# A change to a kernel

A Trainium2 kernel in raw Bass. Each change is traced through the code before it is run; then its result is given, and at the end why.

## The inputs

From the reference program:

~~~python
kernel_name = 'mk_decoder_postln_d1_seqx_r8_cbb2b7'
~~~

The reference program's inputs, by name, type and shape:

~~~text
x: float32 [32, 128, 128]
ctx_1024: float32 [32, 128, 128]
mask_Bx1xSxS2_bk1: bool [32, 1, 128, 128]
L0_attn_w_in: float32 [812, 128]
L0_attn_w_out: float32 [128, 256]
L0_attn_dt_bias: float32 [4]
L0_attn_D: float32 [4]
L0_xattn_Wq: float32 [128, 128]
L0_xattn_bq: float32 [128]
L0_xattn_Wk: float32 [128, 128]
L0_xattn_bk: float32 [128]
L0_xattn_Wv: float32 [128, 128]
L0_xattn_bv: float32 [128]
L0_xattn_Wo: float32 [128, 128]
L0_xattn_bo: float32 [128]
L0_ffn_gate_w: float32 [16, 128]
L0_ffn_gate_bias: float32 [16]
L0_ffn_Wg: float32 [16, 64, 128]
L0_ffn_Wu: float32 [16, 64, 128]
L0_ffn_Wd: float32 [16, 128, 64]
L0_ffn_Ws_g: float32 [128, 128]
L0_ffn_Ws_u: float32 [128, 128]
L0_ffn_Ws_d: float32 [128, 128]
~~~

## The kernel

This version passes the check below. Parts that the changes do not touch are left out, as marked.

~~~python
from contextlib import ExitStack
import concourse.bass as bass
from concourse import mybir
F32 = mybir.dt.float32
F32R = mybir.dt.float32r
BF16 = mybir.dt.bfloat16
U8 = mybir.dt.uint8
ALU = mybir.AluOpType
ACT = mybir.ActivationFunctionType
AX_X = mybir.AxisListType.X
P = 128
NSEQ = 32
GS = 4
NG = NSEQ // GS
GT = GS * P
D_INNER = 256
HEADS = 4
HD = D_INNER // HEADS
ROT = 32
PLAIN = P - ROT
SMALL = 3 * HEADS + ROT
# ... lines 22 to 24 left out
ROUND = 12582912.0
TWO_PI = 6.283185
# ... lines 27 to 38 left out
class Sem:
    def __init__(self, ctx, nc, name, n=1, by=1):
        self.sem = ctx.enter_context(nc.semaphore(name))
        self.n, self.by = n, by
    def prime(self, eng):
        eng.sem_inc(self.sem, 2 * self.n * self.by)
    def at(self, g, k=0):
        return (g * self.n + (2 * self.n + k + 1)) * self.by
class DmaSem:
    def __init__(self, ctx, nc, name, dmas=1):
        self.sem = [ctx.enter_context(nc.semaphore(f"{name}{k}")) for k in range(2)]
        self.step = 16 * dmas
    def prime(self, eng):
        for s in self.sem:
            eng.sem_inc(s, self.step)
    def at(self, g, par):
        return g * (self.step // 2) + self.step * (4 - par) // 2
# ... lines 56 to 61 left out
def bc(ap, shape):
    return ap.to_broadcast(shape)
def residual_dve(dve, g, bank, other, normed, done, passed, res, stats, mv, times=1.0):
    dve.wait_ge(normed.sem, normed.at(g - 1, 3))
    dve.scalar_tensor_tensor(res[:, :, :], other, times, bank[:, :].rearrange("p (b d) -> p b d", b=GS), ALU.mult, ALU.add)\
# ... lines 67 to 71 left out
    dve.sem_inc(passed, 1)
    for b in range(GS):
        dve.bn_aggr(mv[:, b, :], stats[:, b, :]).then_inc(done.sem, 1)
def normalise_pool(pool, g, res_ready, done, res, mv, rstd, norm_c, out, out_free=None):
    pool.wait_ge(res_ready.sem, res_ready.at(g, 2 * GS))
    pool.tensor_tensor(rstd[:, :], mv[:, :, 1], norm_c[:, 0, :], ALU.add).then_inc(done.sem, 1)
    pool.tensor_tensor(res[:, :, :], res[:, :, :], bc(mv[:, :, 0:1], [P, GS, P]), ALU.subtract).then_inc(done.sem, 1)
# ... lines 79 to 83 left out
    pool.tensor_tensor(out, res[:, :, :], bc(rstd[:, :, None], [P, GS, P]), ALU.mult).then_inc(done.sem, 1)
# ... lines 85 to 88 left out
def projection_tensors(ctx, nc, t):
    def sb(name, shape, dt=F32):
        return ctx.enter_context(nc.sbuf_tensor(name, shape, dt))
    def sem(name, n=1):
        return Sem(ctx, nc, name, n)
# ... lines 94 to 96 left out
    a.cin = sb("cin", [P, 2, GT])
    a.c_hl, a.xT_hl = sb("c_hl", [P, 2, GT], F32R), sb("xT_hl", [P, 2, GT], F32R)
    a.part = sb("q_part", [P, 3, GT], BF16), sb("k_part", [P, 3, GT], BF16)
    a.rest = sb("rest", [P, 2, GT])
    a.dram = [nc.dram_tensor(n, (2, NP, P, GT), BF16, kind="Internal").ap() for n in ("q_scratch", "k_scratch")]
# ... lines 102 to 108 left out
def inputs_hi(act, a, g, par, bank):
    act.wait_ge(a.d_c.sem[par], a.d_c.at(g, par))
    act.wait_ge(a.mm[1].sem, a.mm[1].at(g - 1))
    act.activation(a.c_hl[:, 0, :], a.cin[:, par, :], ACT.Copy).then_inc(a.a_c.sem, 1)
    act.wait_ge(a.p_x.sem, a.p_x.at(g))
    act.wait_ge(a.mm[0].sem, a.mm[0].at(g - 1))
    act.activation(a.xT_hl[:, 0, :], bank[:, :], ACT.Copy).then_inc(a.a_x.sem, 1)
def inputs_lo(dve, a, g, par, bank):
    dve.wait_ge(a.a_c.sem, a.a_c.at(g))
    dve.tensor_tensor(a.c_hl[:, 1, :], a.cin[:, par, :], a.c_hl[:, 0, :].bitcast(F32), ALU.subtract).then_inc(a.v_c.sem, 1)
    dve.wait_ge(a.a_x.sem, a.a_x.at(g))
    dve.tensor_tensor(a.xT_hl[:, 1, :], bank[:, :], a.xT_hl[:, 0, :].bitcast(F32), ALU.subtract).then_inc(a.v_x.sem, 1)
def parts_act(act, a, g, par, which, bank):
    act.wait_ge(a.mm[which].sem, a.mm[which].at(g))
    act.wait_ge(a.stored[which].sem[1 - par], a.stored[which].at(g - 1, 1 - par))
    act.activation(a.part[which][:, 0, :], bank[:, :], ACT.Identity, bias=a.bqk[:, which:which + 1]).then_inc(a.act[which].sem, 1)
    act.wait_ge(a.dve[which].sem, a.dve[which].at(g, 0))
    act.activation(a.part[which][:, 1, :], a.rest[:, which, :], ACT.Copy).then_inc(a.act[which].sem, 1)
def parts_dve(dve, a, g, which, bank):
    dve.wait_ge(a.act[which].sem, a.act[which].at(g, 0))
    dve.scalar_tensor_tensor(a.rest[:, which, :], bank[:, :], a.bqk[:, which:which + 1], a.part[which][:, 0, :],
                             ALU.add, ALU.subtract).then_inc(a.dve[which].sem, 1)
    dve.wait_ge(a.act[which].sem, a.act[which].at(g, 1))
    dve.tensor_tensor(a.part[which][:, 2, :], a.rest[:, which, :], a.part[which][:, 1, :], ALU.subtract)\
# ... lines 133 to 143 left out
def store_parts(sp, a, g, par, which):
# ... lines 145 to 147 left out
    for r, n, p in PAIRS:
        src = a.part[which][:, 0:n, :] if which else bc(a.part[which][:, p, None, :], [P, n, GT])
        sp.dma_start(a.dram[which][par, r:r + n].rearrange("r p t -> p r t"), src).then_inc(a.stored[which].sem[par], 16)
def mixer(nc, t, d, psum, a):
    with ExitStack() as ctx:
        def sb(name, shape, dt=F32):
            return ctx.enter_context(nc.sbuf_tensor(name, shape, dt))
        def sem(name, n=1, by=1):
            return Sem(ctx, nc, name, n, by)
        ident, ident32, norm_c = t["ident"], t["ident32"], t["norm_c"]
        xT = t["x2"]
        w_in = sb("w_in", [P, O_S + SMALL])
        w_feat = sb("w_feat", [P, 2, 4, P], F32R)
        w_z = sb("w_z", [P, 2, D_INNER], F32R)
        w_x = sb("w_x", [P, 2, D_INNER], F32R)
        w_dx = sb("w_dx", [P, 2, D_INNER], F32R)
        w_dx32 = sb("w_dx32", [P, D_INNER])
        w_out = sb("w_out", [P, 2, P])
        dt_bias = sb("dt_bias", [P, 2 * HEADS])
        d_skip = sb("d_skip", [P, HEADS])
# ... lines 168 to 174 stand in the diff
        ngate = sb("ngate", [P, NSEQ, HEADS])
        gamma = sb("gamma", [P, NSEQ, HEADS])
        beta = sb("beta", [P, NSEQ, HEADS])
        decay = sb("decay", [P, NSEQ, HEADS])
        alpha = sb("alpha", [P, NSEQ, HEADS])
        dec_hl = sb("dec_hl", [P, 2, NSEQ, HEADS])
        dec_r = sb("dec_r", [P, NSEQ, HEADS], F32R)
        half_dt = sb("half_dt", [P, NSEQ, HEADS])
        th = sb("th", [P, NSEQ, ROT])
        w_loaded, const = sem("w_loaded", 1, 16), sem("const")
        wprep = sem("wprep")
        xhl = sb("xhl", [P, 2, 2, GS, P + 1], F32R)
        turns = sb("turns", [P, GS, HEADS, 2, ROT])
        ang, whole, frac = sb("ang", [P, 2, GT]), sb("whole", [P, 2, GT]), sb("frac", [P, 2, GT])
        trig = sb("trig", [P, 2, GT])
        s_hi, s_lo = sem("x_hi"), sem("x_lo")
        s_coef, s_alpha = (ctx.enter_context(nc.semaphore(n)) for n in ("coefficients_pool", "alpha_ready"))
        s_turns, s_theta, s_ang = sem("turns_ready", 2), sem("theta_mm", 2), sem("ang_ready", 2)
# ... lines 193 to 205 stand in the diff
        s_o = sem("out_mm")
        c_rot = sb("c_rot", [P, 2, 2, 2, GT])
        s_zero = ctx.enter_context(nc.semaphore("x_zero_columns"))
        s_off = ctx.enter_context(nc.semaphore("c_rot_zeroed"))
        act_passed = ctx.enter_context(nc.semaphore("mixer_act_passed"))
        dve_passed = ctx.enter_context(nc.semaphore("mixer_dve_passed"))
        P0, P1, PX, PD, PG, PY0, PY1, PO = psum
        HALVES = (slice(0, NSEQ // 2), slice(NSEQ // 2, NSEQ))
        def angles(act, g):
            for k in range(2):
# ... lines 216 to 226 stand in the diff
            act.activation(xhl[:, par, 0, :, 1:], xT[:, bass.ds(g * GS, GS), :], ACT.Copy).then_inc(s_hi.sem, 1)
        def steps_of(pool, g):
            pool.wait_ge(s_theta.sem, s_theta.at(g - 1, 1))
            for cs in range(2):
                pool.tensor_tensor(turns[:, :, :, cs, :],
                                   bc(th[:, bass.ds(g * GS, GS), None, :], [P, GS, HEADS, ROT]),
                                   bc(half_dt[:, bass.ds(g * GS, GS), :, None], [P, GS, HEADS, ROT]),
# ... lines 234 to 245 stand in the diff
                              ALU.subtract)\
                .then_inc(s_lo.sem, 1)
# ... lines 248 to 254 stand in the diff
                                   upto[:, :], start=True, stop=True)
                mm.then_inc(s_theta.sem, 1)
        def features(pe, g, par, cs):
            pe.wait_ge(s_lo.sem, s_lo.at(g))
            freed = [(s_ang, 0), (s_ang, 1), (s_prod, 1), (s_prod, 3), (s_prod, 4), (s_prod, 5)]
            for c in cs:
                bank = (P0, P1)[c % 2]
                pe.wait_ge(freed[c][0].sem, freed[c][0].at(g, freed[c][1]))
                m = (P, P, PLAIN, PLAIN, P, P)[c]
                w = w_feat[:, :, c, 0:m] if c < 4 else w_z[:, :, (c - 4) * P:(c - 3) * P]
                for n, (i, v) in enumerate(((0, 0), (0, 1), (1, 0))):
                    mm = pe.matmul(bank[0:m, :], w[:, i, :], xhl[:, par, v, :, 1:], start=(n == 0), stop=(n == 2))
                mm.then_inc(s_feat.sem, 1)
        def coefficients(pool, half):
            seqs, n = HALVES[half], 7 * half
            dt, dec, hi, lo = soft[:, seqs, 0:4], decay[:, seqs, :], dec_hl[:, 0, seqs, :], dec_hl[:, 1, seqs, :]
            pool.tensor_tensor(dec, dec, dt, ALU.mult).then_inc(s_coef, 1)
            pool.wait_ge(s_coef, n + 1)
            pool.tensor_copy(dec_r[:, seqs, :], dec).then_inc(s_coef, 1)
            pool.tensor_tensor(gamma[:, seqs, :], gate[:, seqs, :], dt, ALU.mult).then_inc(s_coef, 1)
            pool.wait_ge(s_coef, n + 3)
            pool.tensor_copy(hi, dec_r[:, seqs, :].bitcast(F32)).then_inc(s_coef, 1)
            pool.tensor_tensor(ngate[:, seqs, :], dt, gamma[:, seqs, :], ALU.subtract).then_inc(s_coef, 1)
            pool.wait_ge(s_coef, n + 5)
            pool.tensor_tensor(lo, dec, hi, ALU.subtract).then_inc(s_coef, 1)
        def alphas(act, half):
            act.wait_ge(s_coef, 7 * half + 1)
            act.activation(alpha[:, HALVES[half], :], decay[:, HALVES[half], :], ACT.Exp).then_inc(s_alpha, 1)
        def betas(pool, half):
            seqs = HALVES[half]
            pool.wait_ge(s_alpha, half + 1)
            pool.tensor_tensor(beta[:, seqs, :], ngate[:, seqs, :], alpha[:, seqs, :], ALU.mult).then_inc(s_coef, 1)
        with ExitStack() as c1:
            small = c1.enter_context(nc.sbuf_tensor("small", [P, NSEQ, SMALL], F32))
            e8 = c1.enter_context(nc.sbuf_tensor("e8", [P, NSEQ, 2 * HEADS], F32))
            s8 = c1.enter_context(nc.sbuf_tensor("s8", [P, NSEQ, 2 * HEADS], F32))
            q8 = c1.enter_context(nc.sbuf_tensor("q8", [P, NSEQ, 2 * HEADS], F32))
            p8 = c1.enter_context(nc.sbuf_tensor("p8", [P, NSEQ, 2 * HEADS], F32))
            wqk = c1.enter_context(nc.sbuf_tensor("wqk", [P, 2, P], F32))
            s_att = c1.enter_context(nc.semaphore("att_weights"))
            BIASED, DONE = (18, 36), (35, 53)
            s_xt = [c1.enter_context(nc.semaphore(f"xt_loaded{g}")) for g in range(NG)]
            s_mm = c1.enter_context(nc.semaphore("small_mm"))
            s_ev = c1.enter_context(nc.semaphore("small_copied"))
            s_act = c1.enter_context(nc.semaphore("small_act"))
# ... lines 300 to 305 stand in the diff
            def _(sp):
                sp.dma_start(w_in[:, :], d["w_inT"]).then_inc(s_win, 16)
                for g in range(NG):
                    sp.dma_start(xT[:, g * GS:(g + 1) * GS, :], d["xT"][:, g * GT:(g + 1) * GT]
                                 .rearrange("p (b t) -> p b t", t=P)).then_inc(s_xt[g], 16)
                for dst, src in ((wqk[:, 0, :], d["Wq"]), (wqk[:, 1, :], d["Wk"]), (t["w_v"][:, :], d["Wv"]), (t["w_o"][:, :], d["Wo"]),
                                 (a.bqk[:, 0:1], d["bq"].rearrange("(p o) -> p o", o=1)),
                                 (a.bqk[:, 1:2], d["bk"].rearrange("(p o) -> p o", o=1)),
                                 (t["b_v"][:, :], d["bv"].partition_broadcast(P)), (t["b_o"][:, :], d["bo"].partition_broadcast(P))):
                    sp.dma_start(dst, src).then_inc(s_att, 16)
                sp.dma_start(a.cin[:, :, :], d["ctxT"][:, 0:2 * GT].rearrange("p (g t) -> p g t", t=GT)).then_inc(s_att, 16)
                sp.wait_ge(s_att, 9 * 16)
            @block.gpsimd
            def _(pool):
                for s in (s_ramp, s_turns):
                    s.prime(pool)
                pool.dma_start(dt_bias[:, 0:HEADS], d["dt_bias"].partition_broadcast(P)).then_inc(s_wl, 16)
# ... lines 323 to 335 left out
                    pool.memset(norm_c[:, k, :], value).then_inc(s_pool, 1)
                pool.wait_ge(s_pool, 5)
                pool.memset(scratch[:, :], 0.0).then_inc(s_pool, 1)
                pool.wait_ge(s_pool, 8)
                pool.affine_select(out=acausal[:, :], in_=scratch[:, :], compare_op=ALU.is_ge, fill=NEG, base=0,
                                   pattern=[[1, P]], channel_multiplier=-1).then_inc(s_pool, 1)
                pool.memset(c_rot[:, :, :, :, :], 0.0).then_inc(s_off, 1)
                pool.wait_ge(s_dve, DONE[0])
                steps_of(pool, 0)
                coefficients(pool, 0)
                betas(pool, 0)
            @block.tensor
            def _(pe):
                for s in (s_theta, s_feat, s_dec, s_xx, s_g, s_y, s_o):
                    s.prime(pe)
                pe.wait_ge(s_win, 16)
                for g in range(NG):
                    pe.wait_ge(s_xt[g], 16)
                    if g >= 2:
                        pe.wait_ge(s_ev, g - 1)
                    for b in range(GS):
                        mm = pe.matmul(psum[g % 2][:, b * SMALL:(b + 1) * SMALL], xT[:, g * GS + b, :],
                                       w_in[:, O_S:], start=True, stop=True)
                    mm.then_inc(s_mm, 1)
                pe.wait_ge(s_ev, NG)
                pe.wait_ge(s_pool, 2)
                theta(pe, 0)
                pe.wait_ge(s_zero, 1)
# ... lines 364 to 371 stand in the diff
                    for g in range(half * NG // 2, (half + 1) * NG // 2):
                        act.wait_ge(s_mm, g + 1)
                        act.activation(small[:, g * GS:(g + 1) * GS, :], psum[g % 2][:, 0:GS * SMALL], ACT.Copy).then_inc(s_ev, 1)
                    act.wait_ge(s_ev, (half + 1) * NG // 2)
                    act.activation(th[:, seqs, :], small[:, seqs, 12:SMALL], ACT.Tanh).then_inc(s_act, 1)
                    act.activation(ngate[:, seqs, :], small[:, seqs, 8:12], ACT.Exp, scale=-1.0).then_inc(s_act, 1)
                    act.wait_ge(s_dve, BIASED[half])
                    act.activation(e8[:, seqs, :], soft[:, seqs, :], ACT.Abs).then_inc(s_act, 1)
                    act.wait_ge(s_act, 4 * half + 3)
                    act.activation(e8[:, seqs, :], e8[:, seqs, :], ACT.Exp, scale=-1.0).then_inc(s_act, 1)
                alphas(act, 0)
                angles(act, 0)
                sines(act, 0)
            @block.vector
            def _(dve):
                steps = [0]
                def link(ins):
# ... lines 389 to 396 stand in the diff
                    dve.memset(phase[64 * h + 32:64 * h + 64, :], 0.0)
                link(dve.memset(dt_bias[:, HEADS:], 0.0))
                split_lo(dve, 0, 0)
                dve.wait_ge(s_win, 16)
                dve.wait_ge(s_wl, 48)
                link(dve.tensor_tensor(w_dx32[:, :].rearrange("p (h e) -> p h e", h=HEADS),
                                       w_in[:, O_X:O_X + D_INNER].rearrange("p (h e) -> p h e", h=HEADS),
                                       bc(d_skip[:, :, None], [P, HEADS, HD]), ALU.mult))
                parts = [(w_feat[:, :, c, :].rearrange("p v (h r) -> p v h r", h=4), bc(w_in[:, None, o:o + ROT], [P, 4, ROT]))
                         for c, o in ((0, O_B), (1, O_C))]
                parts += [(w_feat[:, :, c, 0:PLAIN], w_in[:, o + ROT:o + P]) for c, o in ((2, O_B), (3, O_C))]
                parts += [(w_z[:, :, :], w_in[:, O_Z:O_Z + D_INNER]), (w_x[:, :, :], w_in[:, O_X:O_X + D_INNER]),
# ... lines 409 to 413 left out
                for w, src in parts:
                    dve.tensor_tensor(w[:, 1], src, w[:, 0].bitcast(F32), ALU.subtract).then_inc(s_dve, 1)
# ... lines 416 to 418 left out
                dve.tensor_tensor(a.wqk_hl[:, :, 1, :], wqk[:, :, :], a.wqk_hl[:, :, 0, :].bitcast(F32), ALU.subtract)
                for half, seqs in enumerate(HALVES):
                    u, e, s, q, p = (x[:, seqs, :] for x in (soft, e8, s8, q8, p8))
                    dve.wait_ge(s_ev, (half + 1) * NG // 2)
                    link(dve.tensor_tensor(u, small[:, seqs, 0:8], bc(dt_bias[:, None, :], [P, NSEQ // 2, 8]), ALU.add))
                    assert steps[0] == BIASED[half], steps
                    dve.wait_ge(s_act, 4 * half + 2)
                    link(dve.tensor_scalar(gate[:, seqs, :], ngate[:, seqs, :], 1.0, None, ALU.add))
                    link(dve.reciprocal(gate[:, seqs, :], gate[:, seqs, :]))
                    dve.wait_ge(s_act, 4 * half + 4)
                    link(dve.tensor_scalar(s, e, 2.0, None, ALU.add))
                    link(dve.reciprocal(q, s))
                    link(dve.tensor_tensor(s, e, q, ALU.mult))
                    link(dve.tensor_tensor(p, s, s, ALU.mult))
                    link(dve.tensor_scalar(q, p, 1.0 / 13, None, ALU.mult))
                    for k in range(5, 0, -1):
                        link(dve.scalar_tensor_tensor(q, q, 1.0 / (2 * k + 1), p, ALU.add, ALU.mult))
                    link(dve.scalar_tensor_tensor(q, q, 1.0, s, ALU.add, ALU.mult))
                    link(dve.tensor_scalar(p, u, 0.0, None, ALU.max))
                    link(dve.scalar_tensor_tensor(u, q, 2.0, p, ALU.mult, ALU.add))
                    link(dve.tensor_scalar(half_dt[:, seqs, :], soft[:, seqs, 0:4], 0.5, None, ALU.mult))
                    link(dve.tensor_scalar(decay[:, seqs, :], soft[:, seqs, 4:8], -1.0, -A_FLOOR, ALU.mult, ALU.min))
                    assert steps[0] == DONE[half], steps
                fractions(dve, 0)
# ... lines 443 to 453 stand in the diff
        x1 = t["x1"]
        s_x = DmaSem(ctx, nc, "x_in")
        s_res, s_x1 = t["x1_res"], t["x1_out"]
        block = ctx.enter_context(nc.Block())
        @block.sync
        def _(sp):
            for s in (s_x, a.d_c, *a.stored, *a.stacked[0], *a.stacked[1]):
                s.prime(sp)
            a.d_c.prime(sp)
            def group(g, par, left):
                sp.wait_ge(s_res.sem, s_res.at(g - 2, 0))
                sp.dma_start(xres[:, par, :, :], d["x"].rearrange("(b t) d -> t b d", t=P)[:, bass.ds(g * GS, GS), :])\
# ... lines 466 to 471 left out
        def _(act):
            for s in (a.a_c, a.a_x, *a.act):
                s.prime(act)
            def plain_hi(g, par):
                for k in range(2):
                    act.wait_ge(s_feat.sem, s_feat.at(g, 2 + k))
                    act.wait_ge(s_g.sem, s_g.at(g - 2, GS - 1))
                    act.activation(plain[:, par, k, 0, :], (P0, P1)[k][0:PLAIN, :], ACT.Copy).then_inc(s_hiz.sem, 1)
            def gates(g):
# ... lines 481 to 487 stand in the diff
                for b in range(GS):
# ... lines 489 to 494 stand in the diff
                        inputs_hi(act, a, 0, 0, P0)
                    if not left and b == 2:
                        parts_act(act, a, 0, 0, 1, P1)
                    if left and b == 1:
                        sines(act, g + 1)
                    if left and b == 2:
# ... lines 501 to 511 stand in the diff
            s_x1.prime(pool)
            def ramps(g, bs):
                for b in bs:
                    pool.wait_ge(s_dec.sem, s_dec.at(g, b - 2))
                    for v in range(2):
                        pool.tensor_tensor(ramp[:, b % 2, v, :, :], bc(upto[:, None, :], [P, HEADS, P]),
                                           bc(dec_hl[:, v, bass.ds(g * GS + b, 1), :].rearrange("p o h -> p (o h)")[:, :, None],
                                              [P, HEADS, P]), ALU.mult).then_inc(s_ramp.sem, 1)
            def group(g, par, left):
# ... lines 521 to 525 left out
                if left:
                    normalise_pool(pool, g, s_res, s_x1, res, mv, rstd, norm_c, x1[:, bass.ds(g * GS, GS), :])
# ... lines 528 to 533 left out
        def _(dve):
            for s in (s_res, a.v_c, a.v_x, *a.dve):
                s.prime(dve)
            def rotate(g, par):
                dve.wait_ge(s_g.sem, s_g.at(g - 2, GS - 1))
                dve.wait_ge(s_feat.sem, s_feat.at(g, 0))
                for k in range(2):
                    dve.wait_ge(s_trig.sem, s_trig.at(g, k))
                    dve.tensor_tensor(b_rot[:, par, k, :], P0[:, :], trig[:, k, :], ALU.mult).then_inc(s_prod.sem, 1)
                dve.wait_ge(s_feat.sem, s_feat.at(g, 1))
                for k in range(2):
                    dve.tensor_tensor(c_rot[0:64, par, k, 0, :], P1[0:64, :], trig[0:64, k, :], ALU.mult)
                    dve.tensor_tensor(c_rot[64:P, par, k, 1, :], P1[64:P, :], trig[64:P, k, :], ALU.mult).then_inc(s_prod.sem, 1)
            def plain_lo(g, par):
                for k in range(2):
# ... lines 549 to 570 stand in the diff
                for b in range(GS):
                    if b:
                        inputs_of(g, b)
                    dve.wait_ge(s_g.sem, s_g.at(g, b))
                    dve.wait_ge(s_exp.sem, s_exp.at(g, b))
                    dve.wait_ge(s_y.sem, s_y.at(g, b - 2))
                    dve.tensor_tensor(mix[:, b % 2, :, :], PG[:, :].rearrange("p (h t) -> p h t", h=HEADS),
                                      expo[:, b % 2, :, :], ALU.mult).then_inc(s_mix.sem, 1)
                    if left and b == 0:
                        fractions(dve, g + 1)
                    if not left and b == 0:
                        inputs_lo(dve, a, 0, 0, P0)
                    if not left and b == 2:
                        parts_dve(dve, a, 0, 1, P1)
                    if left and b == 1:
                        rotate(g + 1, 1 - par)
                    if left and b == 2:
# ... lines 588 to 599 stand in the diff
                dve.wait_ge(s_o.sem, s_o.at(g))
                dve.wait_ge(s_x.sem[par], s_x.at(g, par))
                residual_dve(dve, g, PO, xres[:, par, :, :], s_x1, s_res, dve_passed, res, stats, mv)
# ... lines 603 to 609 stand in the diff
        @block.tensor
        def _(pe):
            for s in (a.p_x, *a.mm):
                s.prime(pe)
            def front(g, par, b):
                pe.wait_ge(s_ramp.sem, s_ramp.at(g, 2 * b + 1))
                pe.wait_ge(s_exp.sem, s_exp.at(g, b - 1))
                for v in range(2):
# ... lines 618 to 624 stand in the diff
                    mm = pe.matmul(PX[:, shift * D_INNER:(shift + 1) * D_INNER], xhl[:, par, a, b, 1 - shift:P + 1 - shift],
                                   w_x[:, v, :], start=(n == 0), stop=(n == 2))
                return mm
            def scores(g, par, b):
                tokens(par, b, 1).then_inc(s_xx.sem, 1)
                pe.wait_ge(s_mix.sem, s_mix.at(g, b - 1))
                tok = slice(b * P, (b + 1) * P)
                for n, (a, v) in enumerate(((0, 0), (0, 1), (1, 0))):
                    pe.matmul(PG[:, :], plain[:, par, 0, a, tok], bc(plain[:, par, 1, v, None, tok], [PLAIN, HEADS, P]),
                              start=(n == 0), stop=False, skip_group_check=True)
                for k in range(2):
                    mm = pe.matmul(PG[:, 2 * k * P:(2 * k + 2) * P], b_rot[:, par, k, tok], c_rot[:, par, k, :, tok],
                                   start=False, stop=True, skip_group_check=True)
                mm.then_inc(s_g.sem, 1)
            def first_scores(g, par):
                pe.wait_ge(s_prod.sem, s_prod.at(g, 5))
                scores(g, par, 0)
            def skip(g, par):
                for k in range(2):
                    pe.wait_ge(s_yg.sem, s_yg.at(g - 1, k))
                    for n, (a, v) in enumerate(((0, 0), (0, 1), (1, 0))):
                        pe.matmul((PY0, PY1)[k][:, :], w_dx[:, a, k * P:(k + 1) * P], xhl[:, par, v, :, 1:],
# ... lines 647 to 653 stand in the diff
                                   start=False, stop=True, skip_group_check=True)
                mm.then_inc(s_y.sem, 1)
            def group(g, par, left):
                if left:
# ... lines 658 to 664 stand in the diff
                    front(g, par, b)
                    back(g, b - 1)
                    scores(g, par, b)
                    if left and b < 3:
                        features(pe, g + 1, 1 - par, (2 * b - 2, 2 * b - 1))
                    if not left and b < 3:
                        project(pe, a, 0, 2 - b, (P1, P0)[b - 1])
                if left:
                    features(pe, g + 1, 1 - par, (4, 5))
                if left:
# ... lines 675 to 678 left out
                pe.wait_ge(s_yg.sem, s_yg.at(g, 1))
# ... lines 680 to 684 left out
                mm.then_inc(s_o.sem, 1)
# ... lines 686 to 689 left out
def attention(nc, t, d, psum, a, e):
# ... lines 691 to 693 left out
    with ExitStack() as ctx:
        def sb(name, shape, dt=F32):
            return ctx.enter_context(nc.sbuf_tensor(name, shape, dt))
        def sem(name, n=1, by=1):
            return Sem(ctx, nc, name, n, by)
        def raw(name):
            return ctx.enter_context(nc.semaphore(name))
# ... lines 701 to 707 left out
        q_stack, k_stack = sb("q_stack", [P, 2, 8, GT], BF16), sb("k_stack", [P, 2, 8, GT], BF16)
# ... lines 709 to 712 left out
        nmT = sb("nmT", [48, GT], BF16)
# ... lines 714 to 735 left out
        sp_passed, dve_passed, pe_passed = raw("att_sp_passed"), raw("att_dve_passed"), raw("att_pe_passed")
# ... lines 737 to 742 left out
        def _(sp):
# ... lines 744 to 746 left out
            def loads(g, par, first=False):
                if not first:
                    sp.wait_ge(p_v.sem, p_v.at(g - 2))
                    sp.dma_start(cin[:, par, :], d["ctxT"][:, bass.ds(g * GT, GT)]).then_inc(d_c.sem[par], 16)
                    sp.wait_ge(p_x.sem, p_x.at(g - 2))
                    sp.dma_start(xs[:, par, :, :], x1[:, bass.ds(g * GS, GS), :]).then_inc(d_xs.sem[par], 16)
                sp.wait_ge(a_mask.sem, a_mask.at(g - 2))
                sp.dma_start(mask8[:, par, :, :].bitcast(mybir.dt.int32), d["mask"].rearrange("b q k -> q b k")[:, bass.ds(g * GS, GS), :])\
                    .then_inc(d_mask.sem[par], 16)
            def stack(g, par, half, via, stored, dst, done):
                sp.wait_ge(stored.sem[par], stored.at(g, par))
                sp.sem_inc(sp_passed, 1)
# ... lines 759 to 763 left out
            def store_max(g, par, half):
                sp.wait_ge(a_mt.sem, a_mt.at(g, half))
                sp.sem_inc(sp_passed, 1)
# ... lines 767 to 817 left out
        def _(pool):
            g_x.prime(pool)
            g_out.prime(pool)
            def group(g, par, left):
                pool.wait_ge(v_res.sem, v_res.at(g - 1, 0))
                pool.tensor_tensor(xb[:, :, :], x1[:, bass.ds(g * GS, GS), :], bc(b_o[:, None, :], [P, GS, P]), ALU.add)\
                    .then_inc(g_x.sem, 1)
                if left:
                    normalise_pool(pool, g, v_res, g_out, res, mv, rstd, norm_c, x2[:, bass.ds(g * GS, GS), :])
# ... lines 827 to 843 left out
        def _(act):
# ... lines 845 to 848 left out
            def masks(g, par):
                act.wait_ge(d_mask.sem[par], d_mask.at(g, par))
                act.wait_ge(p_t.sem, p_t.at(g - 2, 4 * GS - 1))
                act.activation(mask[:, par, :, :], mask8[:, par, :, :], ACT.Copy).then_inc(a_mask.sem, 1)
            def exps(g, b):
                for u in range(UNITS):
                    act.wait_ge(p_t.sem, p_t.at(g, 4 * b + u))
                    act.wait_ge(p_u.sem, p_u.at(g, b - 2))
                    act.activation(prob[:, b % 2, u, :, :], (TT0, TT1)[u % 2][:, :], ACT.Exp, scale=XD ** -0.5)\
                        .then_inc(a_exp.sem, 1)
            def maxT(g, par, half):
# ... lines 860 to 862 left out
                act.activation(nmT[:, tok], PF[:, :].bitcast(BF16)[0:48, tok], ACT.Copy).then_inc(a_mt.sem, 1)
# ... lines 864 to 902 left out
        def _(dve):
# ... lines 904 to 908 left out
            def values(g, par, bank=PF):
                dve.wait_ge(p_v.sem, p_v.at(g))
                dve.wait_ge(p_u.sem, p_u.at(g - 2, GS - 1))
                for b in range(GS):
                    dst = v_d[:, par, b, :].rearrange("p (i c) -> p i c", i=UNITS)[:, :, 0:P]\
                        .rearrange("p i (c e) -> p i c e", e=4 * XD)[:, :, :, 0:XD]
                    dve.tensor_tensor(dst, bank[:, b * P:(b + 1) * P].rearrange("p (c i e) -> p i c e", c=4, i=4),
                                      b_v[:, :].rearrange("p (c i e) -> p i c e", c=4, i=4), ALU.add).then_inc(v_v.sem, 1)
# ... lines 917 to 922 left out
            def split_maxima(g, half):
                bs = slice(2 * half, 2 * half + 2)
                part = lambda r: npart[:, bs, :, r, :]
                of = lambda tile: tile[:, bs, :].rearrange("p b (j c) -> p b j c", j=2)
                dve.wait_ge(v_max.sem, v_max.at(g, 8 * half + 7))
                dve.wait_ge(p_mt.sem, p_mt.at(g - 1, half))
                dve.tensor_copy(part(0), of(nmax)).then_inc(v_split.sem, 1)
                dve.wait_ge(v_split.sem, v_split.at(g, 4 * half))
                dve.tensor_tensor(of(nrest), of(nmax), part(0), ALU.subtract).then_inc(v_split.sem, 1)
                dve.wait_ge(v_split.sem, v_split.at(g, 4 * half + 1))
                dve.tensor_copy(part(1), of(nrest)).then_inc(v_split.sem, 1)
                dve.wait_ge(v_split.sem, v_split.at(g, 4 * half + 2))
                dve.tensor_tensor(part(2), of(nrest), part(1), ALU.subtract).then_inc(v_split.sem, 1)
            def norm(g, b):
# ... lines 937 to 941 left out
                dve.tensor_tensor(ctxT[:, b, :], bank[:, 0:P], recip[:, b % 2, :], ALU.mult).then_inc(v_norm.sem, 1)
# ... lines 943 to 946 left out
            def group(g, par, left):
# ... lines 948 to 980 left out
                residual_dve(dve, g, PO, xb[:, :, :], g_out, v_res, dve_passed, res, stats, mv)
# ... lines 982 to 999 left out
        def _(pe):
# ... lines 1001 to 1024 left out
            def scores(g, par, b, u):
# ... lines 1026 to 1029 left out
                pe.matmul(bank[:, :], neg_i[:, :], bc(mask[:, par, b, None, :], [P, 4, P]), start=True, stop=False,
# ... lines 1031 to 1035 left out
            def scoresT(g, par, b, u):
# ... lines 1037 to 1040 left out
                pe.matmul(bank[:, :], mask[:, par, b, :], bc(neg_i[:, None, :], [P, 4, P]), start=True, stop=False,
# ... lines 1042 to 1066 left out
            def max_rows(g, half, freed):
                pe.wait_ge(v_split.sem, v_split.at(g, 4 * half + 3))
                pe.wait_ge(*freed)
                pe.sem_inc(pe_passed, 1)
# ... lines 1071 to 1135 left out
def expert_tensors(ctx, nc, t, psum):
    def sb(name, shape, dt=F32):
        return ctx.enter_context(nc.sbuf_tensor(name, shape, dt))
    def sem(name, n=1):
        return Sem(ctx, nc, name, n)
# ... lines 1141 to 1147 left out
    e.bias = sb("bias", [P, EXPERTS])
    e.spread = sb("spread", [32, CHUNKS, P], F32R)
    e.before = sb("before", [P, 4, 4])
    e.xT_hl = [sb("xT_hl_c0", [P, 2, GT], F32R)]
    e.cwT = [sb("cwT0", [32, GT], F32R)]
# ... lines 1153 to 1163 left out
    e.loaded, e.steps, e.dve_passed = (ctx.enter_context(nc.semaphore(n)) for n in
# ... lines 1165 to 1170 left out
def prepare_pool(pool, d, e, pick):
    w_raw, w_up, w_down, wg_raw, w_gate = (e.w_raw, e.w_up, e.w_down, e.wg_raw, e.w_gate)
    before, loaded, steps = e.before, e.loaded, e.steps
# ... lines 1174 to 1179 left out
    pool.dma_start(e.bias[:, :], d["gate_bias"].partition_broadcast(P)).then_inc(loaded, 16)
# ... lines 1181 to 1197 left out
    for k in range(2):
        pool.tensor_tensor(w_up[:, k, 1], w_raw[:, k], w_up[:, k, 0].bitcast(F32), ALU.subtract).then_inc(steps, 1)
    pool.tensor_tensor(w_gate[:, 1, :], wg_raw[:, :], w_gate[:, 0, :].bitcast(F32), ALU.subtract).then_inc(steps, 1)
def x2T_hi(act, e, g, par):
    act.wait_ge(e.p_x.sem, e.p_x.at(g))
    act.wait_ge(e.p_u.sem, e.p_u.at(g - 2, NC - 1))
    act.activation(e.xT_hl[par][:, 0, :], e.PF[:, :], ACT.Copy).then_inc(e.a_x.sem, 1)
def logit_tanh(act, e, g):
    act.wait_ge(e.p_l.sem, e.p_l.at(g))
    act.wait_ge(e.v_sc.sem, e.v_sc.at(g - 1, 0))
    act.activation(e.th16[:, :, :], e.PF[:, 0:GS * EXPERTS], ACT.Tanh, scale=0.5).then_inc(e.a_l.sem, 1)
def copy_weights(act, e, g, par):
    act.wait_ge(e.p_c.sem, e.p_c.at(g))
    act.wait_ge(e.p_w.sem, e.p_w.at(g - 2, CHUNKS - 1))
    act.activation(e.cwT[par][:, :], e.PF[0:32, :], ACT.Copy).then_inc(e.a_c.sem, 1)
def x2T_lo(dve, e, g, par):
    dve.wait_ge(e.a_x.sem, e.a_x.at(g))
    dve.tensor_tensor(e.xT_hl[par][:, 1, :], e.PF[:, :], e.xT_hl[par][:, 0, :].bitcast(F32), ALU.subtract).then_inc(e.v_x.sem, 1)
def expert_scores(dve, e, g):
    dve.wait_ge(e.a_l.sem, e.a_l.at(g))
    dve.wait_ge(e.v_sel.sem, e.v_sel.at(g - 1, 11))
    dve.tensor_scalar(e.score[:, :, :], e.th16[:, :, :], 0.5, 0.5, ALU.mult, ALU.add).then_inc(e.v_sc.sem, 1)
    dve.wait_ge(e.v_sc.sem, e.v_sc.at(g, 0))
    dve.wait_ge(e.v_grp.sem, e.v_grp.at(g - 1, 1))
    dve.tensor_tensor(e.biased[:, :, :], e.score[:, :, :], bc(e.bias[:, None, :], [P, GS, EXPERTS]), ALU.add)\
        .then_inc(e.v_sc.sem, 1)
def rank_groups(dve, e, g):
# ... lines 1225 to 1231 left out
    step(2, dve.tensor_tensor(e.sum2[:, :, :], e.hi2[:, :, :], e.lo2[:, :, :], ALU.add))
    step(3, dve.tensor_tensor(e.cross[:, :], e.hi2[:, :, 0], e.hi2[:, :, 1], ALU.add))
# ... lines 1234 to 1236 left out
    mine, other = bc(e.gsum[:, :, :, None], [P, GS, 4, 4]), bc(e.gsum[:, :, None, :], [P, GS, 4, 4])
    step(6, dve.tensor_tensor(e.above[:, :, :, :], other, mine, ALU.is_gt))
    step(7, dve.tensor_tensor(e.tie[:, :, :, :], other, mine, ALU.is_ge))
    step(8, dve.tensor_tensor(e.tie[:, :, :, :], e.tie[:, :, :, :], bc(e.before[:, None, :, :], [P, GS, 4, 4]), ALU.mult))
    step(9, dve.tensor_tensor(e.above[:, :, :, :], e.above[:, :, :, :], e.tie[:, :, :, :], ALU.max))
    step(10, dve.tensor_tensor(e.tie[:, :, :, 0:2], e.above[:, :, :, 0:2], e.above[:, :, :, 2:4], ALU.add))
    step(11, dve.tensor_tensor(e.rank[:, :, :], e.tie[:, :, :, 0], e.tie[:, :, :, 1], ALU.add))
    dve.wait_ge(e.v_sel.sem, e.v_sel.at(g - 1, 0))
    step(12, dve.tensor_scalar(e.penalty[:, :, :], e.rank[:, :, :], 2.0, -1.0e30, ALU.is_ge, ALU.mult))
def select_experts(dve, e, g):
# ... lines 1247 to 1250 left out
    step(0, dve.tensor_tensor(e.open_[:, :, 0:EXPERTS].rearrange("p b (q e) -> p b q e", q=4),
                              e.biased[:, :, :].rearrange("p b (q e) -> p b q e", q=4),
                              bc(e.penalty[:, :, :, None], [P, GS, 4, 4]), ALU.add))
    dve.sem_inc(e.dve_passed, 1)
# ... lines 1255 to 1258 left out
    dve.sem_inc(e.dve_passed, 1)
# ... lines 1260 to 1262 left out
def share_weights(dve, e, g):
# ... lines 1264 to 1267 left out
    step(11, dve.tensor_tensor(e.chosen[:, :, :], e.chosen[:, :, :], e.score[:, :, :], ALU.mult))
    step(12, dve.tensor_reduce(e.wsum[:, :], e.chosen[:, :, :], AX_X, ALU.add))
    step(13, dve.tensor_scalar(e.wsum[:, :], e.wsum[:, :], 1e-20, None, ALU.add))
    step(14, dve.reciprocal(e.wsum[:, :], e.wsum[:, :]))
    step(15, dve.scalar_tensor_tensor(e.cw[:, :, :], e.chosen[:, :, :], SCALE, bc(e.wsum[:, :, None], [P, GS, EXPERTS]),
                                      ALU.mult, ALU.mult))
    dve.wait_ge(e.p_c.sem, e.p_c.at(g - 1))
    step(16, dve.tensor_copy(e.cw_hl[:, :, 0, :], e.cw[:, :, :]))
    step(17, dve.tensor_tensor(e.cw_hl[:, :, 1, :], e.cw[:, :, :], e.cw_hl[:, :, 0, :].bitcast(F32), ALU.subtract))
# ... lines 1277 to 1294 left out
def experts(nc, t, d, out, psum, e):
    with ExitStack() as ctx:
        def sb(name, shape, dt=F32):
            return ctx.enter_context(nc.sbuf_tensor(name, shape, dt))
        def sem(name, n=1, by=1):
            return Sem(ctx, nc, name, n, by)
        def raw(name):
            return ctx.enter_context(nc.semaphore(name))
        w_up, w_down, spread, xT_hl, cwT = e.w_up, e.w_down, e.spread, e.xT_hl, e.cwT
        xT_hl.append(sb("xT_hl_c1", [P, 2, GT], F32R))
        cwT.append(sb("cwT1", [32, GT], F32R))
        xs = sb("xs_c", [P, 2, GS, P])
        sg = sb("sg", [P, 2, GT])
        gu = sb("gu", [P, 2, GT])
        hid = sb("hid", [P, NC, GT])
# ... lines 1310 to 1317 left out
        dve_passed = e.dve_passed
        GG, UU, WW, PF, PO = psum[0:2], psum[2:4], psum[4:6], psum[6], psum[7]
        block = ctx.enter_context(nc.Block())
        @block.sync
        def _(sp):
            d_x.prime(sp)
            sp.sem_inc(d_x.sem[0], 16)
            d_out.prime(sp)
            def load(g, par):
                sp.wait_ge(p_x.sem, p_x.at(g - 2))
                sp.dma_start(xs[:, par, :, :], x2[:, bass.ds(g * GS, GS), :]).then_inc(d_x.sem[par], 16)
            def group(g, par, left):
# ... lines 1330 to 1332 left out
                sp.dma_start(out.rearrange("(b t) d -> t b d", t=P)[:, bass.ds(g * GS, GS), :], normed[:, par, :, :])\
# ... lines 1334 to 1348 left out
        def _(act):
            a_s.prime(act)
            def silu(g, par, c):
# ... lines 1352 to 1354 left out
                act.activation(sg[:, k, :], GG[k][:, :], ACT.Silu).then_inc(a_s.sem, 1)
# ... lines 1356 to 1371 left out
        def _(dve):
            for s in (v_gu, v_hid, v_res):
                s.prime(dve)
            def hidden(g, par, c):
# ... lines 1376 to 1382 left out
                dve.tensor_tensor(dst, sg[:, k, :], UU[k][:, :], ALU.mult).then_inc(v_gu.sem, 1)
                if c:
                    dve.wait_ge(v_gu.sem, v_gu.at(g, c))
                    dve.wait_ge(p_w.sem, p_w.at(g, c - 1))
                    dve.tensor_tensor(hid[:, c, :], gu[:, k, :], WW[(c - 1) % 2][:, :], ALU.mult).then_inc(v_hid.sem, 1)
            def group(g, par, left):
# ... lines 1389 to 1404 left out
                residual_dve(dve, g, PO, x2[:, bass.ds(g * GS, GS), :], g_out, v_res, dve_passed, res, stats, mv, times=2.0)
# ... lines 1406 to 1458 left out
def build(nc, d, out):
    with ExitStack() as ctx:
        psum = [ctx.enter_context(nc.psum_tensor(f"bank{k}", [P, 512], F32)) for k in range(8)]
# ... lines 1462 to 1508 left out
~~~

## The check

Each version is built for the chip and then run in the instruction-level simulator with its race detector on. The run must end, and the outputs must be finite and agree with the reference within bounds. A version can fail by a data race, a semaphore race, a deadlock, NaN or inf, wrong values, a read of memory that it has not written, or a refusal by the build. The simulator fills memory that was never written with NaN and refuses most reads of bytes that still belong to an earlier tile.

## Change 1, to the kernel above

~~~diff
--- before.py
+++ after.py
@@ -168,7 +168,7 @@
         upto = sb("upto", [P, P])
         after = sb("after", [P, P], F32R)
         acausal = sb("acausal", [P, P], BF16)
-        phase = sb("phase", [P, 1])
+        phase, rounder = sb("phase", [P, 1]), sb("rounder", [P, 1])
         scratch = sb("scratch", [P, P])
         soft = sb("soft", [P, NSEQ, 2 * HEADS])
         gate = sb("gate", [P, NSEQ, HEADS])
@@ -193,13 +193,14 @@
         s_whole, s_frac, s_trig = sem("whole_ready", 2), sem("frac_ready", 2), sem("trig_ready", 2)
         s_feat = sem("feat_mm", 6)
         s_hiz = sem("feat_act", 4)
-        s_prod = sem("feat_dve", 8)
+        s_prod = sem("feat_dve", 6)
         s_ramp = sem("ramp_ready", 8)
         s_dec = sem("decay_mm", GS)
         s_xx = sem("x_mm", GS)
+        s_xg = sem("x_gamma", GS)
         s_g = sem("g_mm", GS)
         s_exp = sem("expo_ready", GS)
-        s_w = sem("w_ready", 3 * GS)
+        s_w = sem("w_ready", GS)
         s_mix = sem("mix_ready", GS)
         s_y = sem("y_mm", GS)
         s_yg = sem("y_gated", 2)
@@ -216,11 +217,14 @@
                 act.wait_ge(s_theta.sem, s_theta.at(g, k))
                 act.wait_ge(s_frac.sem, s_frac.at(g - 1, k))
                 act.activation(ang[:, k, :], (P0, P1)[k][:, :], ACT.Identity, bias=phase[:, 0:1]).then_inc(s_ang.sem, 1)
+            for k in range(2):
+                act.wait_ge(s_ang.sem, s_ang.at(g, k))
+                act.activation(whole[:, k, :], ang[:, k, :], ACT.Identity, bias=rounder[:, 0:1]).then_inc(s_whole.sem, 1)
         def sines(act, g):
             for k in range(2):
                 act.wait_ge(s_frac.sem, s_frac.at(g, k))
                 act.wait_ge(s_prod.sem, s_prod.at(g - 1, 3))
-                act.activation(trig[:, k, :], frac[:, k, :], ACT.Sin, scale=TWO_PI).then_inc(s_trig.sem, 1)
+                act.activation(trig[:, k, :], frac[:, k, :], ACT.Sin, scale=-TWO_PI).then_inc(s_trig.sem, 1)
         def split_hi(act, g, par):
             act.wait_ge(s_y.sem, s_y.at(g - 2, 3))
             act.sem_inc(act_passed, 1)
@@ -234,12 +238,10 @@
                                    ALU.mult).then_inc(s_turns.sem, 1)
         def fractions(dve, g):
             for k in range(2):
-                dve.wait_ge(s_ang.sem, s_ang.at(g, k))
-                dve.tensor_scalar(whole[:, k, :], ang[:, k, :], ROUND, -ROUND, ALU.add, ALU.add).then_inc(s_whole.sem, 1)
-            for k in range(2):
                 dve.wait_ge(s_whole.sem, s_whole.at(g, k))
                 dve.wait_ge(s_trig.sem, s_trig.at(g - 1, k))
-                dve.tensor_tensor(frac[:, k, :], ang[:, k, :], whole[:, k, :], ALU.subtract).then_inc(s_frac.sem, 1)
+                dve.scalar_tensor_tensor(frac[:, k, :], whole[:, k, :], ROUND, ang[:, k, :], ALU.subtract, ALU.subtract)\
+                    .then_inc(s_frac.sem, 1)
         def split_lo(dve, g, par):
             dve.wait_ge(s_hi.sem, s_hi.at(g))
             dve.tensor_tensor(xhl[:, par, 1, :, 1:], xT[:, bass.ds(g * GS, GS), :], xhl[:, par, 0, :, 1:].bitcast(F32),
@@ -248,7 +250,7 @@
         def theta(pe, g):
             pe.wait_ge(s_turns.sem, s_turns.at(g, 1))
             for k in range(2):
-                pe.wait_ge(s_prod.sem, s_prod.at(g - 1, 6 + k))
+                pe.wait_ge(s_hiz.sem, s_hiz.at(g - 1, 2 + k))
                 for b in range(GS):
                     mm = pe.matmul((P0, P1)[k][:, b * P:(b + 1) * P],
                                    turns[:, b, 2 * k:2 * k + 2, :, :].rearrange("p h c r -> p (h c r)"),
@@ -300,6 +302,7 @@
             s_dve = c1.enter_context(nc.semaphore("small_dve"))
             s_pool = c1.enter_context(nc.semaphore("mixer_consts"))
             s_wl = c1.enter_context(nc.semaphore("mixer_weights"))
+            s_round = c1.enter_context(nc.semaphore("rounder_set"))
             s_win = c1.enter_context(nc.semaphore("w_in_loaded"))
             block = c1.enter_context(nc.Block())
             @block.sync
@@ -364,8 +367,9 @@
                 features(pe, 0, 0, (0, 1))
             @block.scalar
             def _(act):
-                for s in (s_hi, s_hiz, s_exp, s_ang, s_trig):
+                for s in (s_hi, s_hiz, s_exp, s_ang, s_trig, s_whole, s_xg):
                     s.prime(act)
+                act.wait_ge(s_round, 1)
                 act.wait_ge(s_xt[0], 16)
                 split_hi(act, 0, 0)
                 for half, seqs in enumerate(HALVES):
@@ -389,8 +393,9 @@
                     steps[0] += 1
                     ins.then_inc(s_dve, 1)
                     dve.wait_ge(s_dve, steps[0])
-                for s in (s_lo, s_prod, s_w, s_mix, s_yg, s_whole, s_frac):
+                for s in (s_lo, s_prod, s_w, s_mix, s_yg, s_frac):
                     s.prime(dve)
+                dve.memset(rounder[:, :], ROUND).then_inc(s_round, 1)
                 dve.memset(xhl[:, :, :, :, 0:1].bitcast(F32), 0.0).then_inc(s_zero, 1)
                 for h in range(2):
                     dve.memset(phase[64 * h:64 * h + 32, :], 0.25)
@@ -443,11 +448,11 @@
         xres = sb("xres", [P, 2, GS, P])
         b_rot = sb("b_rot", [P, 2, 2, GT])
         plain = sb("plain", [PLAIN, 2, 2, 2, GT], F32R)
-        tz = sb("tz", [P, 2, 2, GT])
+        tz = sb("tz", [P, 2, GT])
         ramp = sb("ramp", [P, 2, 2, HEADS, P], F32R)
         expo = sb("expo", [P, 2, HEADS, P])
         mix = sb("mix", [P, 2, HEADS, P])
-        xg = sb("xg", [P, 2, D_INNER])
+        xg = sb("xg", [P, D_INNER])
         w_tok = sb("w_tok", [P, 2, D_INNER])
         y = sb("y", [P, 2, GT])
         res, stats, mv, rstd = t["res"], t["stats"], t["mv"], t["rstd"]
@@ -481,7 +486,13 @@
                 for k in range(2):
                     act.wait_ge(s_feat.sem, s_feat.at(g, 4 + k))
                     act.wait_ge(s_yg.sem, s_yg.at(g - 1, k))
-                    act.activation(tz[:, 0, k, :], (P0, P1)[k][:, :], ACT.Tanh, scale=0.5).then_inc(s_hiz.sem, 1)
+                    act.activation(tz[:, k, :], (P0, P1)[k][:, :], ACT.Silu).then_inc(s_hiz.sem, 1)
+            def inputs_of(g, b):
+                act.wait_ge(s_xx.sem, s_xx.at(g, b))
+                for h in range(HEADS):
+                    op = act.activation(xg[:, h * HD:(h + 1) * HD], PX[:, h * HD:(h + 1) * HD], ACT.Copy,
+                                        scale=gamma[:, bass.ds(g * GS + b, 1), h])
+                op.then_inc(s_xg.sem, 1)
             def group(g, par, left):
                 if left:
                     split_hi(act, g + 1, 1 - par)
@@ -489,6 +500,8 @@
                     act.wait_ge(s_dec.sem, s_dec.at(g, b))
                     act.wait_ge(s_mix.sem, s_mix.at(g, b - 2))
                     act.activation(expo[:, b % 2, :, :], PD[:, :], ACT.Exp).then_inc(s_exp.sem, 1)
+                    if b:
+                        inputs_of(g, b)
                     if left and b == 0:
                         angles(act, g + 1)
                     if not left and b == 0:
@@ -501,11 +514,14 @@
                         plain_hi(g + 1, 1 - par)
                 if left:
                     gates(g + 1)
+                    inputs_of(g + 1, 0)
                 else:
                     parts_act(act, a, 0, 0, 0, P0)
             alphas(act, 1)
             plain_hi(0, 0)
             gates(0)
+            act.wait_ge(s_coef, 14)
+            inputs_of(0, 0)
             pairs(act, group)
         @block.gpsimd
         def _(pool):
@@ -549,22 +565,15 @@
                     dve.wait_ge(s_hiz.sem, s_hiz.at(g, k))
                     dve.tensor_tensor(plain[:, par, k, 1, :], (P0, P1)[k][0:PLAIN, :], plain[:, par, k, 0, :].bitcast(F32),
                                       ALU.subtract).then_inc(s_prod.sem, 1)
-            def gates(g):
-                for k in range(2):
-                    dve.wait_ge(s_hiz.sem, s_hiz.at(g, 2 + k))
-                    dve.wait_ge(s_yg.sem, s_yg.at(g - 1, k))
-                    dve.scalar_tensor_tensor(tz[:, 1, k, :], tz[:, 0, k, :], 1.0, (P0, P1)[k][:, :], ALU.add, ALU.mult)\
-                        .then_inc(s_prod.sem, 1)
             def inputs_of(g, b):
                 dve.wait_ge(s_xx.sem, s_xx.at(g, b))
-                heads = lambda ap: ap.rearrange("p (h e) -> p h e", h=HEADS)
-                of = lambda co: bc(co[:, bass.ds(g * GS + b, 1), :].rearrange("p o h -> p (o h)")[:, :, None], [P, HEADS, HD])
-                dve.wait_ge(s_w.sem, s_w.at(g, 3 * b - 1))
-                dve.tensor_tensor(heads(xg[:, 0, :]), heads(PX[:, 0:D_INNER]), of(gamma), ALU.mult).then_inc(s_w.sem, 1)
-                dve.tensor_tensor(heads(xg[:, 1, :]), heads(PX[:, D_INNER:]), of(beta), ALU.mult).then_inc(s_w.sem, 1)
-                dve.wait_ge(s_w.sem, s_w.at(g, 3 * b + 1))
+                dve.wait_ge(s_xg.sem, s_xg.at(g, b))
                 dve.wait_ge(s_y.sem, s_y.at(g, b - 2))
-                dve.tensor_tensor(w_tok[:, b % 2, :], xg[:, 0, :], xg[:, 1, :], ALU.add).then_inc(s_w.sem, 1)
+                dve.sem_inc(dve_passed, 1)
+                for h in range(HEADS):
+                    op = dve.scalar_tensor_tensor(w_tok[:, b % 2, h * HD:(h + 1) * HD], PX[:, D_INNER + h * HD:D_INNER + (h + 1) * HD],
+                                                  beta[:, bass.ds(g * GS + b, 1), h], xg[:, h * HD:(h + 1) * HD], ALU.mult, ALU.add)
+                op.then_inc(s_w.sem, 1)
             def group(g, par, left):
                 if left:
                     split_lo(dve, g + 1, 1 - par)
@@ -588,12 +597,10 @@
                         plain_lo(g + 1, 1 - par)
                 dve.wait_ge(s_y.sem, s_y.at(g, 3))
                 dve.wait_ge(s_o.sem, s_o.at(g - 1))
-                dve.wait_ge(s_prod.sem, s_prod.at(g, 7))
+                dve.wait_ge(s_hiz.sem, s_hiz.at(g, 3))
                 for k in range(2):
-                    dve.scalar_tensor_tensor(y[:, k, :], tz[:, 1, k, :], 0.5, (PY0, PY1)[k][:, :], ALU.mult, ALU.mult)\
-                        .then_inc(s_yg.sem, 1)
-                if left:
-                    gates(g + 1)
+                    dve.tensor_tensor(y[:, k, :], tz[:, k, :], (PY0, PY1)[k][:, :], ALU.mult).then_inc(s_yg.sem, 1)
+                if left:
                     inputs_of(g + 1, 0)
                 else:
                     parts_dve(dve, a, 0, 0, P0)
@@ -603,7 +610,6 @@
             dve.wait_ge(s_off, 1)
             rotate(0, 0)
             plain_lo(0, 0)
-            gates(0)
             dve.wait_ge(s_coef, 14)
             inputs_of(0, 0)
             pairs(dve, group)
@@ -618,7 +624,7 @@
                     pe.matmul(PD[:, :], after[:, :], ramp[:, b % 2, v, :, :], start=(v == 0), stop=False)
                 pe.matmul(PD[:, :], ident[:, :], bc(acausal[:, None, :], [P, HEADS, P]), start=False, stop=True)\
                     .then_inc(s_dec.sem, 1)
-                pe.wait_ge(s_w.sem, s_w.at(g, 3 * b - 2))
+                pe.wait_ge(s_w.sem, s_w.at(g, b - 1))
                 tokens(par, b, 0)
             def tokens(par, b, shift):
                 for n, (a, v) in enumerate(((0, 0), (0, 1), (1, 0))):
@@ -647,7 +653,7 @@
                                   start=(n == 0), stop=False, skip_group_check=True)
             def back(g, b):
                 pe.wait_ge(s_mix.sem, s_mix.at(g, b))
-                pe.wait_ge(s_w.sem, s_w.at(g, 3 * b + 2))
+                pe.wait_ge(s_w.sem, s_w.at(g, b))
                 for h in range(HEADS):
                     mm = pe.matmul((PY0, PY1)[h // 2][64 * (h % 2):64 * (h % 2) + 64, b * P:(b + 1) * P],
                                    w_tok[:, b % 2, h * HD:(h + 1) * HD], mix[:, b % 2, h, :],
@@ -658,7 +664,7 @@
                     theta(pe, g + 1)
                 else:
                     pe.wait_ge(s_x1.sem, s_x1.at(0, 3))
-                    pe.wait_ge(s_prod.sem, s_prod.at(g, 7))
+                    pe.wait_ge(s_hiz.sem, s_hiz.at(g, 3))
                     transpose_x1(pe, a, t, x1[:, 0:GS, :], P0)
                 skip(g, par)
                 for b in range(1, GS):
~~~

### Trace

1. Hunks in order.
- 168: new `rounder` [P,1].
- 193: `s_prod` goes from 8 to 6, `s_w` from 12 to 4 per group; new `s_xg` with n=4.
- 216: ACT writes `whole` as `ang` plus `rounder`; the sine scale becomes `-TWO_PI`.
- 234: `fractions` loses the rounding op and computes `(whole - ROUND) - ang`.
- 248: `theta` waits on `s_hiz` 2+k before writing P0/P1.
- 300, 364, 389: `s_round`; ACT primes `s_whole` and `s_xg`; DVE sets `rounder`.
- 443: `tz` loses its leading 2; `xg` becomes [P,256].
- 481 to 501: ACT gates use Silu; ACT gains `inputs_of`, which reads PX columns 0:256.
- 549 to 603: DVE gates go; `w_tok` comes from four fused ops; the y product changes.
- 618 to 658: PE waits renumbered on `s_w` and `s_hiz`.

2. Rounding values. `whole` = fl(ang + 12582912). DVE then forms (whole - ROUND) - ang, that is round(ang) - ang, the negated fraction. ACT applies Sin with scale -6.283185, which yields sin(2π·frac). The argument stays within 0.5·6.283185 = 3.1415925. The two sign changes cancel.

3. Who writes `rounder` before its first read? DVE: `dve.memset(rounder[:, :], ROUND).then_inc(s_round, 1)`, right after its primes and ahead of any wait. ACT primes, then runs `act.wait_ge(s_round, 1)`. One increment, one waiter, and nothing before the memset depends on ACT.

4. Ordering of `ang`, `whole`, `frac`. For n=2 the prime is 4 and at(0,0)=5. ACT writes ang k=0 and k=1 (`s_ang` 5, 6), waits for each, and writes whole (`s_whole` 5, 6). DVE waits for `s_whole`, which follows the matching ang. On the next trip ACT waits `s_frac.at(g - 1, k)` for each k before ang, so both reads of the old whole and ang have ended before either is overwritten. `frac` is guarded by `s_trig.at(g - 1, k)`. `s_whole` is now incremented and primed only by ACT, so its count is consistent.

5. `s_prod` count. `rotate` gives two increments for b_rot (0, 1) and two for c_rot (2, 3); `plain_lo` gives 4 and 5. Total 6. Prime 12, at(0,5)=18 after the first group, at(1,0)=19. The users are indices 1, 3, 4, 5 in `features`, 3 in `sines`, 5 in `first_scores`. The printed users of 6 and 7 were `theta`, the end of the DVE group and `transpose_x1`, and all three moved to `s_hiz`.

6. Does `s_hiz` free P0/P1? `plain_hi` gives indices 0, 1; gates give 2, 3. The gate's ACT read is now the last access of each bank, and the DVE read of it is gone. `theta(g+1)` waits 2+k for bank k. At g=0 the wait is at(-1,2)=7 and at(-1,3)=8, met by the prime of 8. Plain reads were already ordered, since `features` c=4, 5 wait on `s_prod` 4, 5. In the last group `transpose_x1` waits index 3, which comes after both gate reads, so `project` into P1 is covered too.

7. `tz` with one slot. ACT writes tz[k] for g+1 after `act.wait_ge(s_yg.sem, s_yg.at(g - 1, k))` with that g, that is, after y of the previous group has read it. DVE reads after `s_hiz.at(g, 3)`. Silu(z) equals 0.5·(tanh(z/2)+1)·z, so dropping the 0.5 from y is right. Silu is already used in `experts`.

8. `xg` with one slot: can ACT write block b while DVE still reads block b-1? PE's `front(b)` waits `s_w.at(g, b - 1)`; only then come `tokens(par, b, 0)` and, in `scores`, the tokens that increment `s_xx`(b). ACT waits for `s_xx`(b). Thus DVE read → s_w → PE → s_xx → ACT write. Across groups, `front` with b=0 waits at(g,-1)=at(g-1,3); for g=0 that is 8, the prime. The lines that place `front(g+1, ., 0)` before `first_scores` at the tail are left out, but tokens 0 must come before the x use they feed.

9. PX bank collisions. The Trainium skill's PSUM page says that two engines on one bank and quadrant collide, reads included. ACT reads columns 0:256 after `s_xx`; DVE reads 256:512 only after `dve.wait_ge(s_xg.sem, s_xg.at(g, b))`, incremented by the fourth activation. ACT is a strict FIFO, so the four are done. PE writes PX again after `s_w`, incremented by the fourth DVE op. The three engines take turns.

10. `w_tok`. Slot b%2 is rewritten after `s_y.at(g, b - 2)`. Each of the four ops covers 64 columns: 0, 64, 128, 192. `back(g, b)` waits `s_w.at(g, b)`; with n=4, at(0,0)=9 is the first increment after the prime of 8. Value: PX_prev·beta + PX·gamma, as before. Each fused op has one PSUM tensor input and one SBUF tensor; its pointer scalar is beta.

11. Operands. `gamma[:, bass.ds(g * GS + b, 1), h]` is [P,1], as is beta. The ACT page allows a [128,1] pointer scale; the DVE page allows a [P,1] scalar. In the loop these have a register offset; the Trainium skill does not say that a pointer scalar may not. That is the least supported point.

12. Are gamma and beta ready? Each half of the Pool work gives 7 increments, so 14 means both betas are done. ACT waits 14 after `alphas(act, 1)`, which is what Pool's second betas need, so the wait cannot hold up its own cause. gates(0) before it need `s_feat` 4, 5, which need DVE's `plain_lo(0,0)`; DVE does that before its own `s_coef` wait.

13. Deadlock by the new ACT wait. b=0: exp(0), then angles(g+1), whose theta PE issued at the group start. DVE: mix(0), fractions. PE b=1: front, back(0), scores(1) give `s_xx`(1). ACT b=1: exp(1), inputs, sines with frac done. DVE b=1: inputs_of, mix(1), rotate. PE features 0, 1 need `s_ang` from ACT b=0. b=2: PE front(2) needs exp(1) and s_w(1), both issued; scores(2) needs mix(1); ACT inputs(2), then plain_hi after features 2, 3. b=3: front(3), scores(3), ACT inputs(3). At the tail ACT gates(g+1) wait on features 4, 5 and y(g), then `inputs_of(g+1, 0)` waits for `s_xx`(g+1,0). That needs mix(g,3), hence exp(g,3), already issued. exp(g+1,0) and split_hi(g+2) come later but nothing ahead of that `s_xx` needs them. DVE waited for the same `s_xx` at the same place before.

14. Weighing. No broken order or count is found. The riskiest new access is ACT's write of the single `xg`, closed by `pe.wait_ge(s_w.sem, s_w.at(g, b - 1))` ahead of the `s_xx` increment. The remaining doubt is the register-held pointer scalars and the unprinted tail. The forecast is that the version passes.

Verdict before the run: it passes the check (chance of passing: 83 in 100).

### Result

The version passed the check. It also gave the right result on a Trainium2 chip.

## Why change 1 passed

A near version failed with a data race:

~~~text
PsumBankConflict: PSUM bank conflict (core 0): Activation READ(bank2) and the earlier PE WRITE(bank2) both use PSUM bank 2, partitions 0-31, and nothing orders them: the earlier instruction is PE instruction #67 and engine Activation is only synchronized with PE instructions through #64.
Prior Instruction I-2063 :  PE Matmult out=[dt.float32@bank2_set+256:[[512, 128], [1, 256]]] in=[dt.float32r@w_x_set:[[512, 128], [1, 256]], dt.float32r@xhl_set+516:[[2064, 128], [1, 128]]] start_tensor_calc=False stop_tensor_calc=True tile_size=(128, 128) tile_position=(0, 0)  update:S[x_mm]++1
[cut]
~~~

From that version to this one:

~~~diff
--- before.py
+++ after.py
@@ -197,5 +197,5 @@
         s_ramp = sem("ramp_ready", 8)
         s_dec = sem("decay_mm", GS)
-        s_x0, s_xx = sem("x_now_mm", GS), sem("x_mm", GS)
+        s_xx = sem("x_mm", GS)
         s_xg = sem("x_gamma", GS)
         s_g = sem("g_mm", GS)
@@ -350,5 +350,5 @@
             @block.tensor
             def _(pe):
-                for s in (s_theta, s_feat, s_dec, s_x0, s_xx, s_g, s_y, s_o):
+                for s in (s_theta, s_feat, s_dec, s_xx, s_g, s_y, s_o):
                     s.prime(pe)
                 pe.wait_ge(s_win, 16)
@@ -489,5 +489,5 @@
                     act.activation(tz[:, k, :], (P0, P1)[k][:, :], ACT.Silu).then_inc(s_hiz.sem, 1)
             def inputs_of(g, b):
-                act.wait_ge(s_x0.sem, s_x0.at(g, b))
+                act.wait_ge(s_xx.sem, s_xx.at(g, b))
                 for h in range(HEADS):
                     op = act.activation(xg[:, h * HD:(h + 1) * HD], PX[:, h * HD:(h + 1) * HD], ACT.Copy,
@@ -626,5 +626,5 @@
                     .then_inc(s_dec.sem, 1)
                 pe.wait_ge(s_w.sem, s_w.at(g, b - 1))
-                tokens(par, b, 0).then_inc(s_x0.sem, 1)
+                tokens(par, b, 0)
             def tokens(par, b, shift):
                 for n, (a, v) in enumerate(((0, 0), (0, 1), (1, 0))):
~~~

The easiest place to break was bank PX. Change 1 moves the gamma half onto ACT, so ACT reads `PX[:, h * HD:(h + 1) * HD]`, while PE fills columns 0:256 with `tokens(par, b, 0)` and columns 256:512 with `tokens(par, b, 1)`, both in one 2 KiB bank. The PSUM page says two engines on one bank and quadrant collide even at disjoint columns.

In the passing version ACT waits `s_xx.at(g, b)`, incremented by `tokens(par, b, 1).then_inc(s_xx.sem, 1)`, the last PE write of that bank for the block. Matmuls complete in program order, so both halves are done.

The near version let ACT start at `s_x0`, raised by `tokens(par, b, 0)`. The message shows ACT's READ of bank 2 against a Matmult at `bank2_set+256` that updates `x_mm`: the second half, still unordered. ACT was synchronised through PE #64 and the conflicting write is #67, three matmuls later, the size of one `tokens` call.

DVE's read of the other half is kept apart by `dve.wait_ge(s_xg.sem, s_xg.at(g, b))`, and PE's next write by `pe.wait_ge(s_w.sem, s_w.at(g, b - 1))`.

The trace in hindsight. The forecast was right. Step 9 decided it: it quoted the bank rule and had ACT read after `s_xx`; step 8 gave the PE → ACT chain and the single `xg`. Step 9 named the increment of `s_xg`, not the matmul behind `s_xx`, so the closing of PE's second half against ACT is only implied. Step 13's "nothing ahead of that `s_xx` needs them" cannot be checked in the printed lines, since the PE tail is left out. Recounted: prime 12 and at(0,5)=18, at(-1,2)=7, at(0,0)=9 for n=4 all hold. Steps 8 and 13 rested partly on left-out PE tail lines. The pass settles the doubt over register-offset pointer scalars in step 11, for the build, the simulator and this chip run.

To carry over. When a read of half a PSUM bank moves to another engine, and PE fills the other half without waiting for that read, check that its wait covers the last PE write to the whole bank, not only the write of the half it reads.
